# A change to a kernel

A Trainium2 kernel in raw Bass. Each change is traced through the code before it is run; then its result is given, and at the end why.

## The inputs

From the reference program:

~~~python
kernel_name = 'mk_cond_seq_d4_seqx_r4_2cd273'
~~~

The reference program's inputs, by name, type and shape:

~~~text
x: float32 [4, 512, 256]
cond_256: float32 [4, 64]
L0_cond_weight: float32 [256]
L0_cond_bias: float32 [256]
L0_cond_lin_w: float32 [256, 64]
L0_cond_lin_b: float32 [256]
L1_cond_Wd: float32 [128, 256]
L1_cond_bd: float32 [128]
L1_cond_Wu: float32 [256, 128]
L1_cond_bu: float32 [256]
L1_cond_Wdd: float32 [32768, 64]
L1_cond_bdd: float32 [32768]
L1_cond_Wdu: float32 [32768, 64]
L1_cond_bdu: float32 [32768]
L2_cond_norm_w: float32 [256, 64]
L2_cond_up_w: float32 [2048, 256]
L2_cond_down_w: float32 [256, 1024]
L3_cond_attn_gamma_w: float32 [256, 64]
L3_cond_attn_beta_w: float32 [256, 64]
L3_cond_W_q: float32 [256, 256]
L3_cond_W_k: float32 [256, 256]
L3_cond_W_v: float32 [256, 256]
L3_cond_W_o: float32 [256, 256]
L3_cond_attn_alpha_w: float32 [256, 64]
L3_cond_ffn_gamma_w: float32 [256, 64]
L3_cond_ffn_beta_w: float32 [256, 64]
L3_cond_gate_w: float32 [1024, 256]
L3_cond_hidden_w: float32 [1024, 256]
L3_cond_out_w: float32 [256, 1024]
L3_cond_out_b: float32 [256]
L3_cond_ffn_alpha_w: float32 [256, 64]
~~~

## The kernel

This version passes the check below. Parts that the changes do not touch are left out, as marked.

~~~python
from contextlib import ExitStack
import concourse.bass as bass
from concourse import mybir
F32 = mybir.dt.float32
F32R = mybir.dt.float32r
BF16 = mybir.dt.bfloat16
ACT = mybir.ActivationFunctionType
ALU = mybir.AluOpType
AX = mybir.AxisListType
B, L, D = 4, 512, 256
P = 128
C = D // P
T = L // P
CND = 64
BN = 128
FF = 1024
FT = FF // P
HID = 1024
HT = HID // P
NH, DH = 16, 16
G = 4
NG = NH // G
# ... lines 23 to 25 left out
HYP_SCALE = 0.1
# ... lines 27 to 31 left out
HP = 8
HALF_PIECE = 256
# ... lines 34 to 37 left out
HALF = L // 2
HALVES = (slice(0, HALF), slice(HALF, L))
QK_BANK = (2, 3, 7, 4)
# ... lines 41 to 49 stand in the diff
    with ctx:
        def sb(name, shape, dt=F32):
            return ctx.enter_context(nc.sbuf_tensor(name, shape, dt))
        def sem(name):
            return ctx.enter_context(nc.semaphore(name))
# ... lines 55 to 57 left out
        ghw = [sb(f"ghw_{p}", [P, C, 2 * HID], F32R) for p in ("hi", "lo")]
        outw = [sb(f"outw_{p}", [P, HT, D], F32R) for p in ("hi", "lo")]
        downq = sb("downq", [P, FT, D], BF16)
        hypw = sb("hypw", [P, B, 2 * D])
        alphaw = sb("alphaw", [CND, 2 * D])
        wo_alpha = sb("wo_alpha", [P, C, D])
        ident = sb("ident", [P, P])
# ... lines 65 to 68 left out
        prm = sb("prm", [P, NQ])
        condT = sb("condT", [CND, B])
        cond_bc = sb("cond_bc", [CND, P])
        hblk = sb("hblk", [P, 32])
        alpha = sb("alpha", [P, 2 * D])
# ... lines 74 to 76 left out
        eps5, eps6, magic = consts[:, 0:1], consts[:, 1:2], consts[:, 2:3]
# ... lines 78 to 82 left out
        mx = sb("mx", [P, 2, G * T])
        warm = sb("warm", [P, 1])
        rden = sb("rden", [P, T, G])
        mrow = [sb(f"mrow_{p}", [G * T, P], F32R) for p in ("hi", "lo")]
        act_both = sb("act", [P, 2 * C, L], F32R)
        act = [act_both[:, p * C:(p + 1) * C, :] for p in range(2)]
        split = sb("split", [P, 8, L], F32R)
        kst = [sb(f"kst{i}", [P, G // 2, L], F32R) for i in range(3)]
        with nc.sbuf_tensor("early_pieces", [P, 2 * G * L], F32) as early_pieces:
            pass
# ... lines 93 to 99 stand in the diff
        hh_s = [[split[:, 2 * p + n, :] for n in range(2)] for p in range(2)]
        def keys_of(g):
            return kst[(g + 2) % 3]
        def cut(first_col, columns, **dims):
            v = arena[:, first_col:first_col + columns]
            if not dims:
                return v
            names = " ".join(dims)
            first = list(dims)[:-1]
            return v.rearrange(f"p ({names}) -> p {names}", **{k: dims[k] for k in first})
# ... lines 110 to 113 left out
        gl = cut(3072, 1024, r=2, n=512)
        dn_f = cut(3072, 512)
        squares = {"L2": cut(8192, 1024, t=T, d=D), "attention": cut(3072, 1024, t=T, d=D),
                   "SwiGLU": cut(5120, 1024, t=T, d=D)}
        sg = cut(0, 1024, r=2, n=L)
        hh = cut(1024, 1024, r=2, n=L)
        x_tok = cut(4096, 1024, t=T, d=D)
# ... lines 121 to 126 stand in the diff
        xn4 = cut(8192, 1024, t=T, d=D)
        oS = cut(8192, 1024, r=2, n=L)
        qT8 = cut(8192, 1024).bitcast(BF16).rearrange("p (r f n) -> p r f n", r=2, f=FT)
        oT = cut(6144, 1024, c=C, n=L)
        tmpz = fT.rearrange("p c n -> p (c n)").rearrange("p (t d) -> p t d", t=T)
        arena_piece = cut(0, 1024 * ARENA_PIECES, r=ARENA_PIECES, g=4, n=HALF_PIECE)
# ... lines 133 to 146 left out
        bank = [psum[:, i, :] for i in range(8)]
# ... lines 148 to 153 left out
        keys_free = sem("keys_free")
        queries_in = [[sem(f"{e}_queries_in{i}") for i in range(3)] for e in ("even", "odd")]
        keys_lo_in = sem("keys_lo_in")
        keys_in = [sem(f"keys_in{i}") for i in range(3)]
        hblk_set = sem("hblk_set")
        queries_zero = sem("queries_zero")
        act_zero, keys_ones = sem("act_zero"), sem("keys_ones")
        rows_in, out_done = sem("rows_in"), sem("out_done")
        pool_ready = sem("pool_ready")
        x_first, hyp_rest = sem("x_first_in"), sem("hyp_rest")
        d_woalpha = sem("dve_wo_alpha")
        d_held = sem("dve_held")
# ... lines 166 to 171 stand in the diff
         e_max, e_maxT, e_score, e_pvk, e_oT, e_onT, e_wo, e_n2T, e_gh, e_out) = [
            sem("pe_" + n) for n in ("prm wsum alpha l0T down up x2tok vg qT y n1T qk v max maxT score "
                                     "pvk oT onT wo n2T gh out").split()]
        (a_tanh, a_hyp, a_whi, a_sd0, a_x1, a_dn, a_h2, a_x2tok, a_ss2, a_sd2, a_gelu, a_round, a_qT, a_ss3,
         a_sd3, a_h3, a_qk, a_v, a_mrow, a_p, a_o, a_onT, a_ss4, a_sd4, a_h4, a_silu) = [
            sem("act_" + n) for n in ("tanh hyp whi sd0 x1 dn h2 x2tok ss2 sd2 gelu round qT ss3 sd3 h3 qk v "
                                      "mrow p o onT ss4 sd4 h4 silu").split()]
# ... lines 179 to 203 left out
        HYP_BANK = (1, 2, 7)
# ... lines 205 to 208 left out
        def _(sp):
# ... lines 210 to 256 left out
            def stack_q(b, g):
                if g == 0:
                    sp.wait_ge(queries_zero, 2)
                if g >= 3:
                    sp.wait_ge(e_score, b * (NG * T * G) + T * G * (g - 2))
                if g == 2:
                    sp.wait_ge(act_zero, b + 1)
                for e in range(2):
                    for k, part in enumerate((0, 1, 0)):
                        src = split[32 * g + DH * e:32 * g + DH * e + DH, 4 * part:4 * part + 2, :]
                        dst = qst[g % 3][32 * k + DH * e:32 * k + DH * e + DH, e::2, :]
                        sp.dma_start(dst.bitcast(F32), src.bitcast(F32)).then_inc(queries_in[e][g % 3], 16)
                    if g == 0 and e == 0:
                        sp.wait_ge(a_qk, b * 4 + 4)
                        sp.wait_ge(d_qk, b * 4 + 4)
                        sp.dma_start(keys_of(0)[64:96, :, :].bitcast(F32), split[0:32, 6:8, :].bitcast(F32)
                                     ).then_inc(keys_lo_in, 16)
            def maxima_rows(b, g):
                for k, ready in enumerate((a_mrow, d_mrow)):
# ... lines 276 to 300 stand in the diff
        POOL_READY = 4
        @block.gpsimd
        def _(pool):
            pool.memset(hblk[:, 8:32], 0.0).then_inc(hblk_set, 1)
            pool.memset(ident[:, :], 0.0).then_inc(pchain, 1)
# ... lines 306 to 334 left out
            for n in range(LATE, NSPLIT):
                load_stage(n)
                if n == LATE + STAGES - 1:
# ... lines 338 to 348 stand in the diff
                pool.wait_ge(d_qk, b * 4 + 4)
                pool.sem_inc(keys_free, 1)
                stack_k(b, 1)
# ... lines 352 to 357 stand in the diff
            def tanh():
                s.wait_ge(e_prm, 1)
# ... lines 360 to 362 left out
            def store(h):
                m, k = h * SLOT // HP, h * SLOT % HP
                s.wait_ge(a_hyp, SLOT * (h + 1))
                for g in range(4):
                    col = (g * HP + k) * 512
# ... lines 368 to 370 left out
            def hyp(n):
# ... lines 372 to 375 left out
                s.activation(hy[:, h % 2, n % SLOT, :], bank[HYP_BANK[n % 3]], ACT.Copy,
                             scale=HYP_SCALE).then_inc(a_hyp, 1)
# ... lines 378 to 386 left out
            def affine(b, done, src, cols, col_s, col_b, hi, signal, full=fT):
                for k in range(2):
                    for c in range(C):
                        if k == 0 and done is not None:
                            s.wait_ge(done, b * C + c + 1)
                        scale = w_sq[:, c:c + 1] if col_s is None else prm[:, col_s + c:col_s + c + 1]
# ... lines 393 to 409 left out
            def front_x1(f, full=fT):
                s.wait_ge(d_batch, f + 1)
                affine(f, e_l0T, lambda c: bank[4 + c], slice(0, L), None, Q_B0, inp[0], a_x1, full)
            def front_bottleneck(f, full=dn_f):
                s.wait_ge(e_down, f + 1)
                for dst in (dn_s[0], full):
                    s.activation(dst, bank[4], ACT.Relu, bias=vec[:, V_BD:V_BD + 1]).then_inc(a_dn, 1)
            def front_h2(f):
                for c in range(C):
# ... lines 419 to 424 stand in the diff
                                 ACT.Copy).then_inc(a_x2tok, 1)
            def front_rms(f):
                s.wait_ge(a_x2tok, f * 2 + 2)
                square(range(T), x2_tok, squares["L2"], SS2, a_ss2)
                s.wait_ge(a_ss2, f * T + T)
                root(slice(0, T), SS2, SD2, a_sd2)
                s.activation(warm[:, :], eps6, ACT.Gelu)
# ... lines 432 to 435 left out
            def batch(b, last, first=False):
                def rounded(t):
                    s.wait_ge(d_scale, b * T + t + 1)
                    for _, cols in quantised_parts(t):
                        s.activation(hbuf[:, t % 2, cols], hbuf[:, t % 2, cols], ACT.Identity,
                                     scale=stat[:, SQ, t:t + 1], bias=magic).then_inc(a_round, 1)
# ... lines 442 to 476 left out
                half_affine(b, 1, e_n1T, 1, Q_GA, Q_BA, inp[0], a_h3)
                for n in range(4):
                    s.wait_ge(e_qk, b * 4 + n + 1)
                    s.activation(qk_s[0][n], bank[QK_BANK[n]], ACT.Copy, scale=SCALE if n < 2 else 1.0
                                 ).then_inc(a_qk, 1)
                for h in range(2):
                    s.wait_ge(e_v, b * 2 + h + 1)
# ... lines 484 to 494 stand in the diff
                        s.wait_ge(e_oT, b * (NG + 1) + g - 1)
                    s.activation(oS[:, g % 2, cols], bank[6][:, cols], ACT.Copy).then_inc(a_o, 1)
                def heads_turned(c, h=0):
                    s.wait_ge(e_onT, b * 3 + c + h + 1)
                    if c == 0:
# ... lines 500 to 505 stand in the diff
                        n = g * T * G + k
                        kb, i = k // G, k % G
                        s.wait_ge(e_score, b * (NG * T * G) + n + 1)
                        if i == 0 and g * T + kb >= 2:
                            s.wait_ge(e_pvk, b * (NG * T) + g * T + kb - 1)
                        s.activation(probs[:, kb % 2, i, :], bank[3 + n % RING], ACT.Exp).then_inc(a_p, 1)
# ... lines 512 to 522 left out
                if not last:
                    deviation(b + 1)
                for h in range(2):
                    s.wait_ge(d_x4, b * 2 + h + 1)
                    square((2 * h, 2 * h + 1), x4_tok, squares["SwiGLU"], SS, a_ss4)
                    s.wait_ge(a_ss4, b * T + 2 * h + 2)
# ... lines 529 to 547 stand in the diff
                hyp(n)
                if n == AT_PARAMS:
# ... lines 550 to 552 left out
                if n == AT_TURN:
                    front_x1(0, x2T)
                if n == AT_DOWN:
                    front_bottleneck(0, first_dn)
                while ns < min(LATE, n * LATE // (NPIECE - 4)):
# ... lines 558 to 563 stand in the diff
                batch(b, False)
            batch(B - 1, True)
        @block.vector
        def _(v):
            count = [0]
            def step(ins):
                count[0] += 1
                ins.then_inc(chain, 1)
# ... lines 572 to 608 left out
            def subtract(lo, full, hi, signal):
                v.tensor_tensor(lo, full, hi, ALU.subtract).then_inc(signal, 1)
            def lo_parts(count, ready, hi, lo, signal, cols=slice(0, L), full=fT):
                for c in range(C):
                    v.wait_ge(ready, count * (2 * C) + C + c + 1)
                    subtract(lo[:, c, cols], full[:, c, cols], hi[:, c, cols], signal)
            def front_stats(f, first=None):
# ... lines 616 to 622 left out
                v.sem_inc(d_held, 1)
                for t in range(T):
                    ins = v.bn_aggr(mv[:, t, :], bn[:, t, :])
                ins.then_inc(d_mv, 1)
            def front_params(f):
                v.tensor_copy(prm[:, :], prm_all[:, bass.ds(f, 1), :].rearrange("p o q -> p (o q)")
                              ).then_inc(d_batch, 1)
                v.wait_ge(a_sd0, f + 1)
                v.reciprocal(stat[:, RS0, :], stat[:, SD0, :]).then_inc(d_rs0, 1)
            def front_norm(f):
                v.wait_ge(d_rs0, f + 1)
                for t in range(T):
                    v.tensor_scalar(x_tok[:, t, :], x_tok[:, t, :], mv[:, t, 0:1], stat[:, RS0, t:t + 1],
                                    ALU.subtract, ALU.mult).then_inc(d_xn, 1)
            def front_weights(f):
                wb = hypw[:, bass.ds(f, 1), :].rearrange("p o n -> p (o n)")
                v.tensor_copy(hyp_s[0], wb).then_inc(d_whi, 1)
                v.wait_ge(d_whi, f + 2)
                subtract(hyp_s[1], wb, hyp_s[0], d_hyp)
            def first_weights(m):
                cols = slice(D * m, D * m + D)
# ... lines 644 to 655 left out
            def front_bottleneck(f, full=dn_f):
                v.wait_ge(a_dn, f * 2 + 2)
                subtract(dn_s[1], full, dn_s[0], d_dn)
            def front_x2(f, c, full=fT):
                v.wait_ge(e_up, f * C + c + 1)
                v.scalar_tensor_tensor(x2T[:, c, :], bank[5 - c], vec[:, V_BU + c:V_BU + c + 1],
                                       full[:, c, :], ALU.add, ALU.add).then_inc(d_x2, 1)
            def front_h2(f):
                for c in range(C):
                    v.wait_ge(a_h2, f * C + c + 1)
                    v.scalar_tensor_tensor(inp[1][:, c, :], x2T[:, c, :], prm[:, Q_S2 + c:Q_S2 + c + 1],
                                           inp[0][:, c, :], ALU.mult, ALU.subtract).then_inc(d_h2, 1)
# ... lines 668 to 681 stand in the diff
                    if k < NSPLIT:
                        weights(k)
            def batch(b, last, first=False):
                v.tensor_copy(cond_bc[:, :], condT[:, bass.ds(b, 1)].to_broadcast([CND, P])).then_inc(d_prm, 1)
# ... lines 686 to 698 left out
                def alphas():
                    v.wait_ge(e_alpha, b + 1)
                    v.tensor_copy(alpha[:, :], bank[7]).then_inc(d_alpha, 1)
                    v.wait_ge(d_alpha, b + 1)
                    v.tensor_tensor(alpha_ob[:, :], alpha[:, D:2 * D], outb[:, :], ALU.mult)
                    if first:
                        v.wait_ge(vow_in, 16)
                    v.tensor_tensor(wo_alpha[:, :, :], vow[:, :, D:2 * D],
                                    alpha[:, 0:D].unsqueeze(1).to_broadcast([P, C, D]), ALU.mult
                                    ).then_inc(d_woalpha, 1)
                for t in range(T):
                    for j in range(2):
# ... lines 711 to 714 left out
                        v.scalar_tensor_tensor(hbuf[:, t % 2, 512 * j:512 * j + 512], bank[2 * (n % 2)],
                                               stat[:, RS2, t:t + 1], gl[:, n % 2, :], ALU.mult,
                                               ALU.mult).then_inc(d_h, 1)
                        if j == 0:
# ... lines 719 to 722 left out
                            v.wait_ge(d_am, b * (3 * T) + 3 * t + 1)
                            v.tensor_scalar(first_amc, am, 1e-5, 1.0 / 127.0, ALU.max, ALU.mult).then_inc(d_am, 1)
# ... lines 725 to 733 stand in the diff
                    v.tensor_reduce(am, hbuf[:, t % 2, 512:FF], AX.X, ALU.max, apply_absolute_value=True
                                    ).then_inc(d_am, 1)
                    v.wait_ge(d_am, b * (3 * T) + 3 * t + 3)
                    v.scalar_tensor_tensor(amc, am, 1.0 / 127.0, first_amc, ALU.mult, ALU.max).then_inc(d_amc, 1)
                    v.wait_ge(d_amc, b * T + t + 1)
                    v.reciprocal(sq, amc).then_inc(d_scale, 1)
                    v.tensor_scalar(dq, amc, wstat[:, 1:2], None, ALU.mult).then_inc(d_dq, 1)
# ... lines 741 to 756 left out
                for n in range(4):
                    v.wait_ge(a_qk, b * 4 + n + 1)
                    v.scalar_tensor_tensor(qk_s[1][n], bank[QK_BANK[n]], SCALE if n < 2 else 1.0,
                                           qk_s[0][n], ALU.mult, ALU.subtract).then_inc(d_qk, 1)
                def maxima(u):
                    g, k = u // (G * T), u % (G * T)
                    v.wait_ge(e_max, b * NU + u + 1)
                    if k == 0 and g >= 2:
                        v.wait_ge(e_maxT, b * NG + g - 1)
                    col = HEAD_ORDER[k // T] * T + k % T
# ... lines 767 to 773 stand in the diff
                    o = bank[HEADS_BANK[h]].rearrange("p (t i w) -> p t i w", t=T, i=G)[:, tiles]
                    v.wait_ge(e_oT, b * (NG + 1) + g + h + 1)
                    v.reciprocal(rden[:, tiles, :], o[:, :, :, DH]).then_inc(d_rden, 1)
                    v.wait_ge(d_rden, b * (NG + 1) + g + h + 1)
                    v.tensor_tensor(otok[:, tiles, G * DH * g:G * DH * (g + 1)]
# ... lines 779 to 794 stand in the diff
                            heads_out(g - 1)
                        if k == 4 and g == NG - 1 and not last:
                            front_stats(b + 1)
                for h in range(2):
                    heads_out(NG - 1, h, slice(2 * h, 2 * h + 2))
                for h in range(2):
                    pair = slice(2 * h, 2 * h + 2)
# ... lines 802 to 844 stand in the diff
                if n == AT_PARAMS:
                    v.wait_ge(a_tanh, C)
# ... lines 847 to 876 left out
        def _(pe):
# ... lines 878 to 898 left out
            def product(dst, lhs, rhs, chunks, start=True, stop=True, skip=False, lo_ready=None):
                terms = [(c, a, 0) for c in chunks for a in (0, 1)] + [(c, 0, 1) for c in chunks]
                for n, (c, a, z) in enumerate(terms):
                    if z == 1 and lo_ready is not None:
                        pe.wait_ge(*lo_ready)
                        lo_ready = None
                    ins = pe.matmul(dst, lhs(a, c), rhs(z, c), start=start and n == 0,
                                    stop=stop and n == len(terms) - 1, skip_group_check=skip)
                return ins
# ... lines 908 to 921 left out
            def front_turn(f):
                turn(f, d_xn, e_l0T, (bank[4], bank[5]), x_tok)
# ... lines 924 to 934 left out
            def front_x2tok(f):
                pe.wait_ge(d_x2, f * C + C)
                for k in range(2):
                    for t in (2 * k, 2 * k + 1):
                        for c in range(C):
                            ins = pe.transpose(bank[4 + k][:, (t % 2) * D + P * c:(t % 2) * D + P * c + P],
                                               x2T[:, c, P * t:P * t + P], ident[:, :])
                    ins.then_inc(e_x2tok, 1)
# ... lines 943 to 952 left out
            def batch(b, last, first=False):
                def turn_q(t):
# ... lines 955 to 958 left out
                    for f in range(FT):
                        if f * P in [cols.start for _, cols in quantised_parts(t)]:
                            pe.wait_ge(d_q, b * (T + 1) + t + 1 + (f > 0))
                        ins = pe.transpose(bank[4].bitcast(BF16)[:, P * f:P * f + P],
# ... lines 963 to 967 left out
                def down(t):
# ... lines 969 to 971 left out
                    for f in range(FT):
                        ins = pe.matmul(bank[5 + t % 2][:, 0:D], qT8[:, t % 2, f, :], downq[:, f, :],
                                        start=(f == 0), stop=(f == FT - 1))
                    ins.then_inc(e_y, 1)
                for t in range(T):
                    for j in range(2):
                        n = 2 * t + j
                        if n >= 2:
                            pe.wait_ge(d_h, b * 8 + n - 1)
                        if n >= 1:
# ... lines 982 to 993 stand in the diff
                keep_clock(bank[1], 4)
                down(T - 2)
                def project(h, n):
                    cols = slice(HALF * h, HALF * h + HALF)
                    product(bank[QK_BANK[n]][:, cols], lambda a, c: qkw[a][:, c, P * n:P * n + P],
                            lambda a, c: inp[a][:, c, cols], range(C),
# ... lines 1000 to 1003 left out
                def values(h):
                    for t in (2 * h, 2 * h + 1):
                        for c in range(C):
                            ins = pe.matmul(bank[5 + h][:, D * (t % 2):D * (t % 2) + D],
# ... lines 1008 to 1025 left out
                def max_tile(u):
# ... lines 1027 to 1037 left out
                        else:
                            pe.wait_ge(keys_in[g], b * (3 * 16) + 3 * 16)
                    if u >= RING:
# ... lines 1041 to 1053 stand in the diff
                        pe.wait_ge(a_p, b * (NG * T * G) + k - RING + 1)
                    if kb == 0 and i == 0:
                        if g == 1:
                            pe.wait_ge(keys_ones, b * 2 + 2)
                        pe.wait_ge(rows_in, b * (NG * 32) + 32 * (g + 1))
                    pe.matmul(bank[3 + k % RING], keys_of(g)[0:SROWS, i // 2, P * kb:P * kb + P],
                              qst[g % 3][0:SROWS, i, :], start=True, stop=True).then_inc(e_score, 1)
                def weigh(g, kb):
# ... lines 1062 to 1067 stand in the diff
                                        tile_position=(0, 32 * i))
                    ins.then_inc(e_pvk, 1)
                def turn_heads(g, h=0, tiles=range(T)):
                    pe.wait_ge(a_o, b * (NG + 1) + g + h + 1)
                    if g + 2 < NG:
                        pe.wait_ge(d_mrow, b * NG + g + 3)
                    else:
                        pe.wait_ge(d_on, b * (NG + 1) + g)
                    for t in tiles:
                        ins = pe.transpose(bank[HEADS_BANK[h]][:, P * t:P * t + P], oS[:, g % 2, P * t:P * t + P],
                                           ident[:, :])
                    ins.then_inc(e_oT, 1)
                def turn_out(c, h=0, tiles=range(T)):
                    pe.wait_ge(d_on, b * (NG + 1) + 2 * (c + 1) + h)
                    for t in tiles:
                        ins = pe.transpose(bank[3 * h][:, P * t:P * t + P], otok[:, t, P * c:P * c + P], ident[:, :])
                    ins.then_inc(e_onT, 1)
                def attention_out(t, c):
                    if t == 0 and c == 0:
                        pe.wait_ge(a_onT, b * 3 + 1)
                        pe.wait_ge(d_woalpha, b + 1)
                    ins = pe.matmul(bank[1 + t // 2][:, D * (t % 2):D * (t % 2) + D], oT[:, c, P * t:P * t + P],
                                    wo_alpha[:, c, :], start=(c == 0 and t % 2 == 0), stop=(c == C - 1),
# ... lines 1091 to 1098 stand in the diff
                for g in range(NG):
                    for k in range(T * G):
# ... lines 1101 to 1106 stand in the diff
                        if k % G == 2 and k > G:
                            weigh(g, k // G - 1)
                        if g + 1 < NG and k == TURN_MAX[g]:
# ... lines 1110 to 1124 left out
                    for t in (2 * h, 2 * h + 1):
                        attention_out(t, 1)
                for h in range(2):
# ... lines 1128 to 1145 stand in the diff
                        cols = slice(0, L) if h is None else slice(HALF * h, HALF * h + HALF)
                        for k in range(2):
                            col = k * HID + P * f
                            ins = product(bank[2 * (f % 2) + k][:, cols], lambda a, c: ghw[a][:, c, col:col + P],
# ... lines 1150 to 1169 stand in the diff
                hyp(n)
                if n == AT_PARAMS:
                    parameters()
                    pe.wait_ge(pool_ready, POOL_READY)
                if n == AT_TURN:
                    front_turn(0)
# ... lines 1176 to 1232 left out
~~~

## The check

Each version is built for the chip and then run in the instruction-level simulator with its race detector on. The run must end, and the outputs must be finite and agree with the reference within bounds. A version can fail by a data race, a semaphore race, a deadlock, NaN or inf, wrong values, a read of memory that it has not written, or a refusal by the build. The simulator fills memory that was never written with NaN and refuses most reads of bytes that still belong to an earlier tile.

## Change 1, to the kernel above

~~~diff
--- before.py
+++ after.py
@@ -41,9 +41,14 @@
 TURN_MAX = (8, 8, 8)
 HEADS_BANK = (7, 4)
 TURN_HEADS = 12
+TURN_BANK = (5, 7, 7, 7)
+AT_ALPHA, ALPHA_OUT = 0, 3
 HEAD_ORDER = (0, 2, 1, 3)
 RING = 3
 LEAD = 5
+KEPT = 3
+NOW = HT - KEPT
+KEPT_ACC = (6, 7)
 def build(nc, x, cond_t, cond_blk, vec_w, alpha_w, vecs, out_b, hyp_base, hyp_bias, hyp_w,
           up_w, down_w, qk_w, vo_w, gh_w, out_w, out):
     ctx = ExitStack()
@@ -93,7 +98,13 @@
         qst = [sb(f"qst{i}", [P, G, L], F32R) for i in range(2)] + [act_both]
         inp = kst[0:2]
         vals = sb("vals", [P, T, NH, VW])
+        with nc.sbuf_tensor("kept_low", [P, 5120], F32):
+            with nc.sbuf_tensor("kept_even", [P, 2, L], F32R) as kept_even:
+                with nc.sbuf_tensor("kept_mid", [P, 2048], F32):
+                    with nc.sbuf_tensor("kept_odd", [P, 2, L], F32R) as kept_odd:
+                        pass
         arena = sb("arena", [P, 9216])
+        kept_hh = (kept_even, kept_odd)
         dn_s = [split[:, 4 + p, :] for p in range(2)]
         hyp_s = [split[:, 6 + p, :] for p in range(2)]
         qk_s = [[split[:, 4 * p + n, :] for n in range(4)] for p in range(2)]
@@ -121,6 +132,7 @@
         x2T = cut(5120, 1024, c=C, n=L)
         otok = cut(5120, 1024, t=T, d=D)
         x2_tok = x_tok
+        kept_z = cut(8192, 1024, t=T, d=D)
         x4_tok = cut(6144, 1024, t=T, d=D)
         x3_tok = cut(7168, 1024, t=T, d=D)
         xn3 = cut(0, 1024, t=T, d=D)
@@ -166,6 +178,10 @@
         d_whi = sem("dve_hyp_hi")
         chain = sem("dve_chain")
         pchain = sem("pool_chain")
+        e_kept_gh, e_kept_out = sem("pe_kept_gh"), sem("pe_kept_out")
+        a_kept_silu, a_kept_hi = sem("act_kept_silu"), sem("act_kept_hi")
+        d_kept_hh, d_kept_lo, d_kept_ff = sem("dve_kept_hh"), sem("dve_kept_lo"), sem("dve_kept_ff")
+        d_part = sem("dve_part_out")
         e_half = sem("pe_half")
         e_piece = sem("pe_piece")
         (e_prm, e_wsum, e_alpha, e_l0T, e_down, e_up, e_x2tok, e_vg, e_qT, e_y, e_n1T, e_qk, e_v,
@@ -276,25 +292,32 @@
                     sp.wait_ge(ready, b * NG + g + 1)
                     dst = qst[g % 3][KROWS + k:KROWS + k + 1, :, :].rearrange("p i (t n) -> p (i t) n", t=T)
                     sp.dma_start(dst.bitcast(F32), mrow[k][:, :].bitcast(F32)).then_inc(rows_in, 16)
-            def batch(b, last):
+            def results(first_done, rows):
+                for h in range(2):
+                    sp.wait_ge(d_outs, first_done + h)
+                    sp.dma_start(out[rows(h), :].rearrange("(t p) d -> p t d", p=P),
+                                 x4_tok[:, 2 * h:2 * h + 2, :]).then_inc(out_done, 16)
+            def batch(b, last, first=False):
                 if not last:
                     sp.wait_ge(d_x3, b * T + T)
                     sp.dma_start(x_tok[:, :, :], x[bass.ds(b * L + L, L), :].rearrange("(t p) d -> p t d", p=P)
                                  ).then_inc(x_in, 16)
                 sp.wait_ge(a_qk, b * 4 + 2)
                 sp.wait_ge(d_qk, b * 4 + 2)
-                for g in range(3):
+                for g in range(2):
                     stack_q(b, g)
                 maxima_rows(b, 0)
+                stack_q(b, 2)
+                if not first:
+                    results(b * 2 - 1, lambda h: bass.ds(b * L - L + h * HALF, HALF))
                 maxima_rows(b, 1)
                 stack_q(b, 3)
                 maxima_rows(b, 2)
                 maxima_rows(b, 3)
-                for h in range(2):
-                    sp.wait_ge(d_outs, b * 2 + h + 1)
-                    sp.dma_start(out[bass.ds(b * L + h * HALF, HALF), :].rearrange("(t p) d -> p t d", p=P),
-                                 x4_tok[:, 2 * h:2 * h + 2, :]).then_inc(out_done, 16)
-            with sp.Fori(0, B - 1) as b:
+                if last:
+                    results(b * 2 + 1, lambda h: bass.ds(b * L + h * HALF, HALF))
+            batch(0, False, first=True)
+            with sp.Fori(1, B - 1) as b:
                 batch(b, False)
             batch(B - 1, True)
             sp.wait_ge(out_done, 32 * B + 32)
@@ -338,11 +361,8 @@
                     for i in range(2):
                         pool.memset(qst[i][:, :, :].bitcast(F32), 0.0).then_inc(queries_zero, 1)
             pool.wait_ge(pool_ready, POOL_READY)
+            pool.wait_ge(queries_zero, 2)
             with pool.Fori(0, B) as b:
-                pool.wait_ge(e_vg, b * 8 + 1)
-                pool.sem_inc(keys_free, 1)
-                pool.memset(qst[2][:, :, :].bitcast(F32), 0.0).then_inc(act_zero, 1)
-                pool.wait_ge(act_zero, b + 1)
                 pool.wait_ge(a_qk, b * 4 + 4)
                 pool.sem_inc(keys_free, 1)
                 stack_k(b, 0)
@@ -352,6 +372,11 @@
                 for i in range(2):
                     pool.memset(kst[i][KROWS:SROWS, :, :].bitcast(F32), 1.0).then_inc(keys_ones, 1)
                 stack_k(b, 2)
+                pool.wait_ge(keys_ones, b * 2 + 2)
+                pool.wait_ge(e_maxT, b * NG + 1)
+                pool.sem_inc(keys_free, 1)
+                pool.memset(qst[2][:, :, :].bitcast(F32), 0.0).then_inc(act_zero, 1)
+                pool.wait_ge(act_zero, b + 1)
                 stack_k(b, 3)
         @block.scalar
         def _(s):
@@ -419,6 +444,7 @@
                     s.wait_ge(d_x2, f * C + c + 1)
                     s.activation(inp[0][:, c, :], x2T[:, c, :], ACT.Copy,
                                  scale=prm[:, Q_S2 + c:Q_S2 + c + 1]).then_inc(a_h2, 1)
+            def front_tokens(f):
                 for k in range(2):
                     s.wait_ge(e_x2tok, f * 2 + k + 1)
                     s.activation(x2_tok[:, 2 * k:2 * k + 2, :].rearrange("p t d -> p (t d)"), bank[4 + k],
@@ -484,11 +510,20 @@
                     s.activation(vals[:, 2 * h:2 * h + 2, :, 0:DH],
                                  bank[5 + h].rearrange("p (t h d) -> p t h d", t=2, h=NH), ACT.Copy
                                  ).then_inc(a_v, 1)
+                def kept(k):
+                    n = b * KEPT - KEPT + k + 1
+                    s.wait_ge(e_kept_gh, n)
+                    s.activation(sg[:, k % 2, :], bank[3], ACT.Silu).then_inc(a_kept_silu, 1)
+                    s.wait_ge(d_kept_hh, n)
+                    if k >= 2:
+                        s.wait_ge(e_kept_out, n - 2)
+                    s.activation(kept_hh[k % 2][:, 0, :], hh[:, k % 2, :], ACT.Copy).then_inc(a_kept_hi, 1)
                 def maxima_out(g):
                     s.wait_ge(e_maxT, b * NG + g + 1)
                     if g >= 1:
                         s.wait_ge(rows_in, b * (NG * 32) + 32 * g)
-                    s.activation(mrow[0][:, :], bank[7][0:G * T, 0:P], ACT.Copy, scale=-1.0).then_inc(a_mrow, 1)
+                    s.activation(mrow[0][:, :], bank[TURN_BANK[g]][0:G * T, 0:P], ACT.Copy, scale=-1.0
+                                 ).then_inc(a_mrow, 1)
                 def heads_copy(g, cols=slice(0, L)):
                     s.wait_ge(e_pvk, b * (NG * T) + T * (g + 1))
                     if g >= 2:
@@ -500,6 +535,11 @@
                         s.wait_ge(out_done, b * 32 + 32)
                     cols = HALVES[h] if c == 1 else slice(0, L)
                     s.activation(oT[:, c, cols], bank[3 * h][:, cols], ACT.Copy).then_inc(a_onT, 1)
+                if not first:
+                    s.activation(warm[:, :], eps6, ACT.Silu)
+                    for k in range(KEPT):
+                        kept(k)
+                s.activation(warm[:, :], eps6, ACT.Exp)
                 maxima_out(0)
                 for g in range(NG):
                     for k in range(T * G):
@@ -529,19 +569,22 @@
                     root(slice(2 * h, 2 * h + 2), SS, SDN, a_sd4)
                 for h in range(2):
                     half_affine(b, h, e_n2T, 4 + h, Q_GF, Q_BF, act[0], a_h4)
-                for f in range(HT):
-                    s.wait_ge(e_gh, b * HT + f + 1)
+                for f in range(HT if last else NOW):
+                    s.wait_ge(e_gh, b * NOW + f + 1)
                     if f >= 2:
-                        s.wait_ge(d_hh, b * (3 * HT) + 3 * (f - 2) + 1)
+                        s.wait_ge(d_hh, b * (3 * NOW) + 3 * (f - 2) + 1)
                     s.activation(sg[:, f % 2, :], bank[2 * (f % 2)], ACT.Silu).then_inc(a_silu, 1)
-                    if f == 1 and not last:
-                        front_x1(b + 1)
-                    if f == 3 and not last:
-                        front_bottleneck(b + 1)
-                    if f == 6 and not last:
-                        front_h2(b + 1)
-                    if f == 7 and not last:
-                        front_rms(b + 1)
+                    if not last:
+                        if f == 0:
+                            front_x1(b + 1)
+                        if f == 1:
+                            front_bottleneck(b + 1)
+                        if f == 2:
+                            front_h2(b + 1)
+                        if f == 3:
+                            front_tokens(b + 1)
+                        if f == 4:
+                            front_rms(b + 1)
             s.wait_ge(params_in, 16 * 5)
             ns = 0
             for n in range(NPIECE):
@@ -558,6 +601,7 @@
                     weights(ns)
                     ns += 1
             front_h2(0)
+            front_tokens(0)
             front_rms(0)
             batch(0, False, first=True)
             with s.Fori(1, B - 1) as b:
@@ -668,14 +712,24 @@
             def front_rms(f):
                 v.wait_ge(a_sd2, f + 1)
                 v.reciprocal(stat[:, RS2, :], stat[:, SD2, :]).then_inc(d_rs2, 1)
-            def output(f, h):
+            def output(f, h, signal):
                 if h == 0:
-                    v.wait_ge(e_out, f * HT)
+                    v.wait_ge(e_out, f * NOW if signal is d_part else (B - 1) * NOW + HT)
                 pair = slice(2 * h, 2 * h + 2)
                 v.tensor_tensor(tmpz[:, pair, :], bank[6 + h].rearrange("p (t d) -> p t d", t=2),
                                 alpha[:, D:2 * D].unsqueeze(1).to_broadcast([P, 2, D]), ALU.mult).then_inc(d_ff, 1)
                 v.wait_ge(d_ff, f * 2 + h - 1)
                 v.tensor_tensor(x4_tok[:, pair, :], tmpz[:, pair, :], x3_tok[:, pair, :], ALU.add
+                                ).then_inc(signal, 1)
+            def kept_output(b, h):
+                if h == 0:
+                    v.wait_ge(e_kept_out, b * KEPT)
+                pair = slice(2 * h, 2 * h + 2)
+                v.tensor_tensor(kept_z[:, pair, :], bank[KEPT_ACC[h]].rearrange("p (t d) -> p t d", t=2),
+                                alpha[:, D:2 * D].unsqueeze(1).to_broadcast([P, 2, D]), ALU.mult
+                                ).then_inc(d_kept_ff, 1)
+                v.wait_ge(d_kept_ff, b * 2 + h - 1)
+                v.tensor_tensor(x4_tok[:, pair, :], kept_z[:, pair, :], x4_tok[:, pair, :], ALU.add
                                 ).then_inc(d_outs, 1)
             def late_weights(n):
                 for k in (LATE + 2 * n, LATE + 2 * n + 1):
@@ -725,9 +779,7 @@
                         if j == 0 and t >= 1:
                             quantised(t - 1)
                         if n in (1, 2) and not first:
-                            output(b, n - 1)
-                        if n == 6:
-                            alphas()
+                            output(b, n - 1, d_part)
                         if first:
                             late_weights(n)
                     v.wait_ge(d_h, b * 8 + 2 * t + 2)
@@ -767,7 +819,7 @@
                     v.reduce_max(mx[:, g % 2, col:col + 1], bank[u % RING], AX.X).then_inc(d_max, 1)
                 def maxima_lo(g):
                     v.wait_ge(a_mrow, b * NG + g + 1)
-                    v.scalar_tensor_tensor(mrow[1][:, :], bank[7][0:G * T, 0:P], -1.0, mrow[0][:, :], ALU.mult,
+                    v.scalar_tensor_tensor(mrow[1][:, :], bank[TURN_BANK[g]][0:G * T, 0:P], -1.0, mrow[0][:, :], ALU.mult,
                                            ALU.subtract).then_inc(d_mrow, 1)
                 def heads_out(g, h=0, tiles=slice(0, T)):
                     n = tiles.stop - tiles.start
@@ -779,16 +831,40 @@
                                     .rearrange("p t (i w) -> p t i w", i=G), o[:, :, :, 0:DH],
                                     rden[:, tiles, :].unsqueeze(3).to_broadcast([P, n, G, DH]),
                                     ALU.mult).then_inc(d_on, 1)
+                def kept_product(k):
+                    n = b * KEPT - KEPT + k + 1
+                    v.wait_ge(a_kept_silu, n)
+                    v.tensor_tensor(hh[:, k % 2, :], sg[:, k % 2, :], bank[4], ALU.mult).then_inc(d_kept_hh, 1)
+                def kept_low(k):
+                    v.wait_ge(a_kept_hi, b * KEPT - KEPT + k + 1)
+                    subtract(kept_hh[k % 2][:, 1, :], hh[:, k % 2, :], kept_hh[k % 2][:, 0, :], d_kept_lo)
+                if not first:
+                    kept_product(0)
+                    kept_low(0)
                 for u in range(FIRST_MAX):
                     maxima(u)
                     if u == G * T:
                         maxima_lo(0)
+                    if not first:
+                        if u == 6:
+                            kept_product(1)
+                        if u == 8:
+                            kept_low(1)
+                        if u == 12:
+                            kept_product(2)
+                        if u == 14:
+                            kept_low(2)
+                if not first:
+                    for h in range(2):
+                        kept_output(b, h)
                 u = FIRST_MAX
                 for g in range(NG):
                     for k in range(T * G):
                         while u < max_tiles(g, k):
                             maxima(u)
                             u += 1
+                        if g == 1 and k == ALPHA_OUT:
+                            alphas()
                         if g + 1 < NG and k == TURN_MAX[g] + 1:
                             maxima_lo(g + 1)
                         if k == TURN_HEADS and g >= 1:
@@ -802,43 +878,43 @@
                     v.wait_ge(e_wo, b * 2 + h + 1)
                     v.tensor_tensor(x4_tok[:, pair, :], bank[1 + h].rearrange("p (t d) -> p t d", t=2), x3_tok[:, pair, :], ALU.add
                                     ).then_inc(d_x4, 1)
+                if not last:
+                    front_weights(b + 1)
                 for h in range(2):
                     norm(1, h, x4_tok, xn4, a_sd4, d_xn4)
+                if not last:
+                    front_params(b + 1)
+                    front_norm(b + 1)
                 for h in range(2):
                     lo_parts(b * 2 + h, a_h4, act[0], act[1], d_h4, slice(HALF * h, HALF * h + HALF))
                 v.wait_ge(d_x4, b * 2 + 2)
                 v.tensor_tensor(x3_tok[:, :, :], x4_tok[:, :, :],
                                 alpha_ob[:, :].unsqueeze(1).to_broadcast([P, T, D]), ALU.add).then_inc(d_ob, 1)
-                for f in range(HT):
-                    v.wait_ge(a_silu, b * HT + f + 1)
+                for f in range(HT if last else NOW):
+                    n = b * (3 * NOW) + 3 * f
+                    v.wait_ge(a_silu, b * NOW + f + 1)
                     v.tensor_tensor(hh[:, f % 2, :], sg[:, f % 2, :], bank[2 * (f % 2) + 1], ALU.mult
                                     ).then_inc(d_hh, 1)
-                    v.wait_ge(d_hh, b * (3 * HT) + 3 * f + 1)
+                    v.wait_ge(d_hh, n + 1)
                     if f >= 2:
-                        v.wait_ge(e_out, b * HT + f - 1)
+                        v.wait_ge(e_out, b * NOW + f - 1)
                     v.tensor_copy(hh_s[0][f % 2], hh[:, f % 2, :]).then_inc(d_hh, 1)
-                    v.wait_ge(d_hh, b * (3 * HT) + 3 * f + 2)
+                    v.wait_ge(d_hh, n + 2)
                     subtract(hh_s[1][f % 2], hh[:, f % 2, :], hh_s[0][f % 2], d_hh)
                     if not last:
                         if f == 0:
-                            front_params(b + 1)
-                            front_norm(b + 1)
+                            lo_parts(b + 1, a_x1, inp[0], inp[1], d_x1)
                         if f == 1:
-                            front_weights(b + 1)
+                            front_bottleneck(b + 1)
                         if f == 2:
-                            lo_parts(b + 1, a_x1, inp[0], inp[1], d_x1)
-                        if f == 4:
-                            front_bottleneck(b + 1)
-                        if f == 5:
                             front_x2(b + 1, 0)
                             front_x2(b + 1, 1)
-                        if f == 6:
                             front_h2(b + 1)
                 if not last:
                     front_rms(b + 1)
                 if last:
                     for h in range(2):
-                        output(B, h)
+                        output(B, h, d_outs)
             v.sem_inc(out_done, 32)
             ns = 0
             for n in range(NPIECE):
@@ -982,12 +1058,6 @@
                             up(n)
                         if j == 0 and t >= 2:
                             down(t - 2)
-                        if n == 5:
-                            pe.wait_ge(d_prm, b + 1)
-                            if not first:
-                                pe.wait_ge(d_outs, b * 2)
-                            pe.matmul(bank[7], cond_bc[:, :], alphaw[:, :], start=True, stop=True
-                                      ).then_inc(e_alpha, 1)
                     if t >= 1:
                         turn_q(t - 1)
                 pe.wait_ge(d_h, b * 8 + 7)
@@ -1041,13 +1111,43 @@
                         pe.wait_ge(d_max, b * NU + u - RING + 1)
                     pe.matmul(bank[u % RING], qst[g % 3][0:KROWS, i, P * t:P * t + P],
                               keys_of(g)[0:KROWS, i // 2, :], start=True, stop=True).then_inc(e_max, 1)
+                def kept_gate(k):
+                    col = P * (NOW + k)
+                    if k == 0:
+                        pe.wait_ge(a_qk, b * 4 + 4)
+                        pe.wait_ge(d_qk, b * 4 + 4)
+                    else:
+                        pe.wait_ge(d_kept_hh, b * KEPT - KEPT + k)
+                    product(bank[3], lambda a, c: ghw[a][:, c, col:col + P], lambda a, c: act[a][:, c, :], range(C))
+                def kept_hidden(k):
+                    col = HID + P * (NOW + k)
+                    product(bank[4], lambda a, c: ghw[a][:, c, col:col + P], lambda a, c: act[a][:, c, :], range(C)
+                            ).then_inc(e_kept_gh, 1)
+                def kept_out(k, tiles):
+                    if k == 0:
+                        pe.wait_ge(a_v, b * 2 + 2)
+                    pe.wait_ge(d_kept_lo, b * KEPT - KEPT + k + 1)
+                    for t in tiles:
+                        ins = product(bank[KEPT_ACC[t // 2]][:, (t % 2) * D:(t % 2 + 1) * D],
+                                      lambda a, c: kept_hh[k % 2][:, a, P * t:P * t + P],
+                                      lambda a, c: outw[a][:, NOW + k, :], range(1),
+                                      start=(k == 0 and t % 2 == 0), stop=(k == KEPT - 1), skip=True)
+                    if t == T - 1:
+                        ins.then_inc(e_kept_out, 1)
                 def turn_max(g):
                     pe.wait_ge(d_max, b * NU + G * T * (g + 1))
                     if g == 0:
                         pe.wait_ge(a_v, b * 2 + 2)
+                    if g == 2:
+                        pe.wait_ge(d_alpha, b + 1)
                     if g >= 3:
                         pe.wait_ge(d_on, b * (NG + 1) + g - 2)
-                    pe.transpose(bank[7][0:G * T, 0:P], mx[:, g % 2, :], ident[:, :]).then_inc(e_maxT, 1)
+                    pe.transpose(bank[TURN_BANK[g]][0:G * T, 0:P], mx[:, g % 2, :], ident[:, :]).then_inc(e_maxT, 1)
+                def alphas():
+                    pe.wait_ge(d_prm, b + 1)
+                    pe.wait_ge(a_mrow, b * NG + 2)
+                    pe.wait_ge(d_mrow, b * NG + 2)
+                    pe.matmul(bank[7], cond_bc[:, :], alphaw[:, :], start=True, stop=True).then_inc(e_alpha, 1)
                 def score_tile(g, kb, i):
                     k = (g * T + kb) * G + i
                     if k >= RING:
@@ -1062,6 +1162,8 @@
                     pe.wait_ge(a_p, b * (NG * T * G) + (g * T + kb + 1) * G)
                     if kb == 0 and g >= 1:
                         pe.wait_ge(a_o, b * (NG + 1) + g)
+                    if kb == 0 and g == 0 and not first:
+                        pe.wait_ge(d_outs, b * 2)
                     for i in range(G):
                         ins = pe.matmul(bank[6][32 * i:32 * i + VW, :], vals[:, kb, G * g + i, :],
                                         probs[:, kb % 2, i, :], start=(kb == 0), stop=(kb == T - 1),
@@ -1091,8 +1193,30 @@
                                     skip_group_check=True)
                     if c == C - 1 and t % 2 == 1:
                         ins.then_inc(e_wo, 1)
+                if not first:
+                    kept_gate(0)
+                    kept_hidden(0)
                 for u in range(FIRST_MAX):
                     max_tile(u)
+                    if not first:
+                        if u == 2:
+                            kept_gate(1)
+                        if u == 4:
+                            kept_hidden(1)
+                        if u == 6:
+                            kept_out(0, (0, 1))
+                        if u == 7:
+                            kept_out(0, (2, 3))
+                        if u == 8:
+                            kept_gate(2)
+                        if u == 10:
+                            kept_hidden(2)
+                        if u == 12:
+                            kept_out(1, (0, 1))
+                        if u == 13:
+                            kept_out(1, (2, 3))
+                        if u == 15:
+                            kept_out(2, range(T))
                     if u == G * T + 1:
                         turn_max(0)
                 u = FIRST_MAX
@@ -1101,6 +1225,8 @@
                         while u < max_tiles(g, k):
                             max_tile(u)
                             u += 1
+                        if g == 1 and k == AT_ALPHA:
+                            alphas()
                         score_tile(g, k // G, k % G)
                         if k == 2 and g >= 1:
                             weigh(g - 1, T - 1)
@@ -1128,18 +1254,18 @@
                     turn_half(b, h, d_xn4, e_n2T, bank[4 + h], xn4)
                 pe.wait_ge(a_h4, b * 8 + 2)
                 def swiglu_out(f):
-                    pe.wait_ge(d_hh, b * (3 * HT) + 3 * f + 3)
+                    pe.wait_ge(d_hh, b * (3 * NOW) + 3 * f + 3)
                     for t in range(T):
                         ins = product(bank[6 + t // 2][:, (t % 2) * D:(t % 2 + 1) * D],
                                       lambda a, c: hh_s[a][f % 2][:, P * t:P * t + P],
                                       lambda a, c: outw[a][:, f, :], range(1),
-                                      start=(f == 0 and t % 2 == 0), stop=(f == HT - 1), skip=True)
+                                      start=(f == 0 and t % 2 == 0), stop=(f == (HT if last else NOW) - 1), skip=True)
                     ins.then_inc(e_out, 1)
                 if first:
                     pe.wait_ge(d_wlo, NSPLIT)
-                for f in range(HT):
+                for f in range(HT if last else NOW):
                     if f >= 2:
-                        pe.wait_ge(d_hh, b * (3 * HT) + 3 * (f - 2) + 1)
+                        pe.wait_ge(d_hh, b * (3 * NOW) + 3 * (f - 2) + 1)
                     for h in range(2) if f == 0 else (None,):
                         if h == 1:
                             pe.wait_ge(a_h4, b * 8 + 6)
@@ -1150,20 +1276,20 @@
                                           lambda a, c: act[a][:, c, cols], range(C),
                                           lo_ready=(d_h4, b * 4 + 2 * h + 2) if f == 0 and k == 0 else None)
                     ins.then_inc(e_gh, 1)
+                    if f == 0 and not last:
+                        front_turn(b + 1)
+                    if f == 4 and not last:
+                        front_x2tok(b + 1)
                     if f >= 1:
                         swiglu_out(f - 1)
                     if not last:
                         if f == 1:
-                            front_turn(b + 1)
-                        if f == 3:
                             front_down(b + 1)
-                        if f == 5:
+                        if f == 2:
                             front_up(b + 1)
-                        if f == 6:
-                            front_x2tok(b + 1)
                 if not last:
                     front_up_first(b + 1)
-                swiglu_out(HT - 1)
+                swiglu_out((HT if last else NOW) - 1)
             pe.wait_ge(hblk_in, 16)
             pe.wait_ge(hblk_set, 1)
             for n in range(NPIECE):
~~~

### Trace

1. Hunks in order.
- Constants: TURN_BANK=(5,7,7,7), KEPT=3, NOW=5, KEPT_ACC=(6,7).
- SBUF: kept_even and kept_odd, opened and released before arena.
- kept_z = arena 8192; new kept semaphores, d_part.
- SP: output stores move into the next batch; stack_q(2) follows maxima_rows(0); batch 0 is peeled.
- Pool: the qst[2] memset moves behind e_maxT.
- Scalar: front_tokens split off; kept(k); maxima_out uses TURN_BANK; the SwiGLU loop has 5 trips unless last.
- Vector: output takes a signal; kept_output, kept_product and kept_low are new; alphas moves to g=1, k=3; front_weights, front_params and front_norm move ahead of lo_parts.
- PE: kept_gate, kept_hidden, kept_out; alphas at g=1, k=0; front calls move.

2. Placement. kept_low takes 5120 columns, kept_even 1024 (5120..6143), kept_mid 2048, kept_odd 1024 (8192..9215). The total is 9216, arena's width, so SBUF does not grow. kept_even lies on x2T and otok, kept_odd on qT8, oS and kept_z. kept_z is written by Vector after `v.wait_ge(e_kept_out, b * KEPT)`, when PE has finished with kept_odd. oS is first written after e_pvk of group 0, and `weigh` waits `d_outs, b * 2`. Both reuses are ordered.

3. Counts, with B=4. Batches 0, 1, 2 give e_out 5 each and batch 3 gives 8, total 23. The last output waits (B-1)*5+8=23. Batch 1's partial output waits 5. d_ff: batch 1 waits 1 and 2; the last waits 7 and 8 after six earlier increments. d_outs: batch 1's kept_output reaches 2, batch 3's reaches 6, output(B) reaches 8. SP waits 2b-1 and 2b, then 7 and 8. out_done starts at 32 from Vector and ends at 160=32*4+32. All of these agree.

4. Kept pipeline, batch 1. PE writes banks 3 and 4 after a_qk 8 and d_qk 8, which release banks 3, 4 and 7. kept_gate(1) at u=2 waits d_kept_hh 1. Vector's kept_product(0) waits a_kept_silu 1, so the Scalar read of bank 3 and the Vector read of bank 4 are both done. The middle trip: PE issues kept_hidden(1) at u=4 and Vector needs it at u=6. The last trip: PE issues kept_hidden(2) at u=10, Vector multiplies after maxima(12) and subtracts after maxima(14), and PE waits d_kept_lo 3 after max_tile(15). max_tile(15) needs d_max only up to 13, so no cycle forms. The k=2 overwrite of kept_even waits e_kept_out 1, and the low half follows a_kept_hi 3. Scalar's wait on d_kept_hh orders the same-engine read of hh too.

5. Can act be zeroed under the kept matmuls? Pool waits `e_maxT, b * NG + 1`. turn_max(0) is issued at u=17, after kept_out(2) at u=15, and the last act read is at u=10. The Trainium skill states that matmuls complete in program order, so the memset follows. SP's stack_q(2) needs act_zero, and results come after it, so Vector is not held in a circle.

6. Banks. turn_max(0) writes bank 5 after a_v. The first score waits rows_in, behind both mrow readers, before bank 5 is reused. turn_max(1) writes bank 7 at k=8, after weigh(0,0) at k=6 has waited d_outs 2b, so kept accumulator 7 is evacuated. alphas writes bank 7 after a_mrow and d_mrow reach b*NG+2, and turn_max(2) waits d_alpha.

7. The wait on d_outs removed at n=5 also covered bank 6 for down(1). At n=6 PE waits d_h b*8+5, and Vector's output at n=1 and 2 stands earlier, with its own d_ff waits. That closes the bank-6 question. Whether the left-out lines of project wait on d_alpha is not visible.

8. alpha is now rewritten at g=1, after kept_output has used the old value. cond_bc is read by the later matmul, and Vector waits e_alpha before the next batch rewrites it. Both hold.

9. The moved front calls in Vector come next. The order is now norm for both halves, then `front_params(b + 1)`, `front_norm(b + 1)`, then lo_parts with a_h4. front_params begins `v.tensor_copy(prm[:, :], prm_all[:, bass.ds(f, 1), :]...)` with no wait before it. prm is one buffer, `prm = sb("prm", [P, NQ])`. Who still reads it?

10. Scalar runs `half_affine(b, h, e_n2T, 4 + h, Q_GF, Q_BF, act[0], a_h4)`. The printed affine takes its scale from `prm[:, col_s + c:col_s + c + 1]`, and Q_GF is passed as that column. half_affine's own body is left out, but its Q_ columns name prm's layout. These reads start only after e_n2T, hence after PE has transposed what d_xn4 announces.

11. Batch 0: Vector issues norm(1, 1, ...) and signals d_xn4. Nothing then holds the copy of batch 1's parameters. PE must still transpose half 1 and Scalar must wait for it before reading Q_GF and Q_BF for batch 0. No printed wait orders the copy after those reads. The first such wait, on a_h4 in lo_parts, now stands behind the copy. In the earlier code front_params ran at f=0, behind a_silu, which follows both half_affine calls on Scalar's queue. That protection is gone.

12. Could front_params' internal wait help? `v.wait_ge(a_sd0, f + 1)` comes after the copy and concerns deviation(b+1), issued on Scalar before the squares. It orders nothing about the half_affine reads. The same hazard recurs in batches 1 and 2.

13. front_weights moved early writes split[6:8]; the key stacking from there fed scores that are complete by then. front_norm writes x_tok, 4096..5119, away from xn4 and x4_tok. Neither adds a fault in the printed lines.

14. Weighing: the kept pipeline, counts and banks hold. The fault is Vector's write of prm against Scalar's reads for the second norm's affine, unordered in batch 0. The likely timing would also give batch 0 the next batch's parameters, but the race detector should meet the unordered pair first. The forecast is a data race on prm.

Verdict before the run: it fails with a data race (chance of passing: 7 in 100).

### Result

The version failed with a data race.

~~~text
RaceCondition: Single-core race (core 0)
READ(prm) without proper synchronization with prior op WRITE(prm) which is DVE instruction #235, but this READ is only synchronized with DVE instructions through #231.
Prior Instruction I-2269 : DVE TensorCopy out=[dt.float32@prm_set:[[12, 128], [1, 12]]] in=[dt.float32@prm_all_set+12:[[48, 128], [1, 12]]]  update:S[dve_batch]++1
Current Instruction I-878 : ACT Activation wait:S[pe_n2T]>=1 out=[dt.float32r@act_set:[[2048, 128], [1, 256]]] in=[dt.float32@psum_set+2048:[[4096, 128], [1, 256]], dt.float32@prm_set+10:[[12, 128], [1, 1]], dt.float32@prm_set+8:[[12, 128], [1, 1]], 0] func=ActivationFunctionType.Identity  update:S[act_h4]++1
~~~

## Trying a fix

Steps 9 to 11 found it. I-2269, DVE #235, is the `front_params` copy writing `prm`; I-878, the ACT affine behind `pe_n2T`>=1, reads it, synchronized only through DVE #231. The copy must follow both `lo_parts` calls, whose last `a_h4` wait is `b * 8 + 8`.

~~~diff
--- before.py
+++ after.py
@@ -883,9 +883,9 @@
                 for h in range(2):
                     norm(1, h, x4_tok, xn4, a_sd4, d_xn4)
+                for h in range(2):
+                    lo_parts(b * 2 + h, a_h4, act[0], act[1], d_h4, slice(HALF * h, HALF * h + HALF))
                 if not last:
                     front_params(b + 1)
                     front_norm(b + 1)
-                for h in range(2):
-                    lo_parts(b * 2 + h, a_h4, act[0], act[1], d_h4, slice(HALF * h, HALF * h + HALF))
                 v.wait_ge(d_x4, b * 2 + 2)
                 v.tensor_tensor(x3_tok[:, :, :], x4_tok[:, :, :],
~~~

The last `lo_parts` wait covers all eight `a_h4` increments of the batch, so every affine read of `prm` precedes the copy. No count changes, and `front_norm` still precedes the f=0 work; PE's `front_turn` and Scalar's `front_x1` wait for signals that Vector can reach. The remaining risk is a second fault in batch 1's kept pipeline or in left-out lines, because the run stopped in batch 0. That risk is moderate. Chance of passing: 80 in 100.

The patched version failed with a data race.

~~~text
PsumBankConflict: PSUM bank conflict (core 0): Activation READ(psum) and the earlier PE WRITE(psum) both use PSUM bank 0, partitions 0-31, and nothing orders them: the earlier instruction is PE instruction #796 and engine Activation is only synchronized with PE instructions through #778. Two engines may not access one 2048-byte PSUM bank within the same 32-partition quadrant at the same time, reads included and whether or not their bytes overlap (here partitions 0-127 on PE and 0-127 on Activation): the bank is one single-ported RAM per partition and the hardware does not arbitrate. On trn2 the NEFF runs to completion and NRT reports TRAINIUM_NC_ERROR_TYPE_PSUM_COLLISION (NRT_EXEC_COMPLETED_WITH_ERR, code 1004), a colliding read can return corrupted data and a colliding Activation or DVE write is mostly dropped; measured for every pairing of a PE write, an Activation read or write and a DVE read or write in one block, clean across quadrants and across banks. Order the two with a semaphore wait, or put them on different banks. (neuron-cc's scheduler fences such pairs, in a pass concou
~~~

### A second try, on top of the first

The first fault is gone; one that it hid now shows. The message, cut at its end, says that ACT reads bank 0 after PE #796 wrote it, synchronized only through #778. `NOW` made the last trip f=4, whose products fill banks 0 and 1; the old f=7 used 2 and 3. Scalar waits `e_x2tok` in `front_tokens` at f=3, before `silu` of f=4. From there, twelve `swiglu_out(3)` matmuls and likely the first six of `front_up_first` make eighteen, which gives #796. The latter's body is left out, but it likely fills banks 0 and 1. A repair can hold it until both readers finish. Vector's product for f=4 waits for `a_silu` and reads bank 1 itself, so its first `d_hh` increment covers both. A wait there keeps the call before the final `swiglu_out`.

~~~diff
--- before.py
+++ after.py
@@ -1289,4 +1289,5 @@
                             front_up(b + 1)
                 if not last:
+                    pe.wait_ge(d_hh, b * (3 * NOW) + 3 * (NOW - 1) + 1)
                     front_up_first(b + 1)
                 swiglu_out((HT if last else NOW) - 1)
~~~

The count is `b * 15 + 13`, the multiply of f=4, which follows Scalar's read of bank 0 and is Vector's read of bank 1. It also covers banks 2 and 3 of f=3. Its inputs, the f=4 products, the `front_x2tok` transposes and `swiglu_out(2)`, are issued before the wait, so no cycle forms. Batch 1's kept pipeline and left-out waits have perhaps not been checked yet, which keeps a third fault possible. Chance of passing: 77 in 100.

The patched version passed the check.

The pass confirms the two orders together; neither was run alone to a pass. The wait cures the bank fault: it holds `front_up_first` behind the silu and the multiply of f=4, and not behind the copy and the subtraction that follow them. The second try named `swiglu_out(2)` among the inputs of that multiply, which is not so: the last `e_out` wait before it, at f=3, needs `b * NOW + 2`, which `swiglu_out(1)` gives. There is still no cycle. Changing the banks of that trip is another place to mend. The left-out body of `front_up_first` stays a guess, though the count of eighteen fits it. The patched version was not run on a chip.

## Why change 1 failed

The rule for `prm` is in the Trainium skill's architecture overview: engines run in parallel, and unsynced access to the same memory is a real hazard. Before the change the copy ran at f == 0 behind `v.wait_ge(a_silu, b * HT + f + 1)`, and Scalar issues that silu after both `half_affine` calls. A chip could scale batch 0 with batch 1's parameters (not run).

The second rule is in the Trainium skill's PSUM page: two engines must not access one bank and quadrant at the same time, so a PE write has to be ordered against the reads of that bank and quadrant by other engines. Before the change, parity alone kept the last trip's banks apart from those that `front_up_first` likely fills, because `HT` is even. `NOW` is odd, and the last trip lands on the same banks. A chip could report the collision and return wrong data to the reader.

The trace in hindsight. The forecast of the first result was right. Steps 9 to 11 decided it, and they hold.

Step 10 rested on the left-out body of `half_affine`, and the first message's reads at `prm_set+10` and `prm_set+8` settle it. Step 14's statement that the banks hold is not borne out: once `prm` was ordered, the next run stopped on bank 0. Step 6 followed the banks of the kept pipeline and the attention, but not those of the shortened SwiGLU loop against the moved end of batch.

Step 7 left open whether `project` waits on `d_alpha`. A wait there for this batch's count would have been a deadlock, since Vector's `alphas` now comes later, so the passing run excludes it. Step 14's guess that the timing would also give wrong parameters was not tested.

To carry over. When the reload of a single-buffered parameter tile is moved earlier on one engine, list the other engines' remaining reads of the old values and find the wait before the new place that counts the last of them. A wait that the moved block used to stand behind does not travel with it. When a loop that alternates banks gets another trip count, check again which banks its last trip leaves in use and what is written right after it.
